# A change to a kernel

A Trainium2 kernel in raw Bass. Each change is traced through the code before it is run; then its result is given, and at the end why.

## The inputs

From the reference program:

~~~python
kernel_name = 'mk_audio_tower_d1_tok_audfeat2048_r4_aa2db9'
~~~

The reference program's inputs, by name, type and shape:

~~~text
x: float32 [64, 750, 1]
L0_tok_W: float32 [512, 128]
L0_tok_b: float32 [512]
L0_attn_Wq: float32 [512, 512]
L0_attn_Wk: float32 [512, 512]
L0_attn_Wv: float32 [512, 512]
L0_attn_Wo: float32 [512, 512]
L0_ffn_w_gate_up: float32 [4096, 512]
L0_ffn_w_down: float32 [512, 2048]
~~~

## The kernel

This version passes the check below. Parts that the changes do not touch are left out, as marked.

~~~python
from contextlib import ExitStack
import concourse.bass as bass
from concourse import mybir
F32 = mybir.dt.float32
F32R = mybir.dt.float32r
ALU = mybir.AluOpType
ACT = mybir.ActivationFunctionType
AX_X = mybir.AxisListType.X
P = 128
B, SEQ = 64, 750
PATCH, STRIDE = 128, 64
NPOS = len(range(0, SEQ - PATCH + 1, STRIDE))
TOK = NPOS * B
NT = TOK // P
D, H, HD = 512, 16, 32
KT = D // P
NG, GB, NQ = 2, 32, 4
# ... lines 18 to 22 left out
BR = 32
EPS = 1e-5
BIG = 3.4028234663852886e38
CUTS = {"ident": P, "cosk": NT * HD, "sink": NT * HD, "cosq": NT * HD, "sinq": NT * HD,
        "band": NPOS * NPOS, "rank": NPOS}
CONSTS = sum(CUTS.values())
QUADRANTS = [[(0, n) for n in range(0, 4)], [(0, n) for n in range(4, 8)],
             [(g, n) for g in range(2) for n in (8, 9)],
             [(1, n) for n in range(0, 4)], [(1, n) for n in range(4, 8)]]
PROJECT = [("k", 0), ("q", 0), ("k", 1), ("q", 1), ("k", 2), ("q", 2), ("v", 0), ("v", 1), ("v", 2),
# ... lines 33 to 40 stand in the diff
WO = [1, 0, 2, 4, 3]
POOL_SCORES = [(0, 5), (0, 7), (0, 9), (1, 5), (1, 7)]
POOL_VALUES = [(0, 9), (0, 8), (1, 8), (1, 7), (1, 4)]
# ... lines 44 to 51 stand in the diff
A, Z = 0, 1
FIRST, TILES = (0, 2), (2, 3)
GATE = (((5, 0), (6, 0)), ((5, 0), (7, 0)))
UP = (((5, 2 * P), (6, 2 * P)), ((6, 0), (0, 0)))
# ... lines 56 to 63 stand in the diff
def audio_tower(nc, patches, w_tok, b_tok, w_k, w_q, w_v, w_o, w_ffn, consts, regroup, out):
    ctx = ExitStack()
    with ctx:
        def sb(name, shape, dt=F32, stack=ctx):
            return stack.enter_context(nc.sbuf_tensor(name, shape, dt))
        def sem(name):
            return ctx.enter_context(nc.semaphore(name))
        def f32(ap):
            return ap.bitcast(F32)
        ps = ctx.enter_context(nc.psum_tensor("ps", [P, 8, 512], F32))
        const = sb("const", [P, CONSTS])
        at, cut = 0, {}
        for name, width in CUTS.items():
# ... lines 77 to 86 stand in the diff
        neghalf = sb("neghalf", [P, 1])
# ... lines 88 to 94 stand in the diff
        ob = sb("ob", [P, 3, D])
        silu = sb("silu", [P, 2, 3 * P])
        rot_mem = ExitStack()
        rot_cos = sb("rot_cos", [P, 2, D], F32, rot_mem)
        rot_sin = sb("rot_sin", [P, 2, D], F32, rot_mem)
        rot = sb("rot", [P, ROT, D], F32, rot_mem)
        v_out = sb("v_out", [P, 2, D], F32, rot_mem)
        rot_mem.close()
        gu = sb("gu", [P, 2, 3 * P])
        hT = sb("hT", [P, 2, 2, 3 * P], F32R)
        sb("fill", [P, (4 + ROT + 2) * D - 6 * P - 12 * P])
# ... lines 106 to 119 stand in the diff
        rowv = sb("rowv", [P, 2, NPOS, HQ])
# ... lines 121 to 126 stand in the diff
        v_gone = [sem(f"v_gone{n}") for n in range(2)]
# ... lines 128 to 136 stand in the diff
        xnT_mm, xT_hi, xT_lo = sem("xnT_mm"), sem("xT_hi"), sem("xT_lo")
        project_mm, rot_read, rot_sum, v_sb = sem("project_mm"), sem("rot_read"), sem("rot_sum"), sem("v_sb")
        score_pool, score_sum = sem("score_pool"), sem("score_sum")
        exp_in, exp_out = sem("exp_in"), sem("exp_out")
        probs, pv_dve, pv_pool, pv_mm = sem("probs"), sem("pv_dve"), sem("pv_pool"), sem("pv_mm")
        attn_hi, attn_lo, wo_mm = sem("attn_hi"), sem("attn_lo"), sem("wo_mm")
        wgu_hi, wgu_lo, wd_hi, wd_lo, gu_mm, silu_done, gu_prod, hT_hi, hT_lo, down_mm, out_sb = (
            [sem(f"{n}_{p}") for p in "ab"] for n in
            ("wgu_hi", "wgu_lo", "wd_hi", "wd_lo", "gu_mm", "silu_done", "gu_prod", "hT_hi", "hT_lo", "down_mm", "out_sb"))
        dve_step = sem("dve_step")
        def repeated(ap, dim, n):
            ap = ap.unsqueeze(dim)
            return ap.broadcast_to([n if d == dim else size for d, size in enumerate(ap.shape)])
        def mm3(pe, dst, lhs, rhs, first, last):
            for n, (a, b) in enumerate(((0, 0), (0, 1), (1, 0))):
                ins = pe.matmul(dst, lhs[a], rhs[b], start=first and n == 0, stop=last and n == 2)
            return ins
        def rotated(eng, g, i):
            for t in ((0, 1, 2), (3, 4, 2))[g][:i // 4 + 1]:
                eng.wait_ge(dma_kq[t], 16 * 2 * len({group for group, _ in QUADRANTS[t]}))
        def values_arrived(eng, g):
            eng.wait_ge(dma_v[g], 16 * 3)
        def rotation_done(eng):
            for buffer in range(ROT):
                eng.wait_ge(rot_gone[buffer], 64 * len(range(buffer, len(ROTATE), ROT)))
            for buffer in range(2):
# ... lines 163 to 177 stand in the diff
                                     v_all[:, g, 0:i + 1].rearrange("p j (h d) -> p j h d", d=HD),
                                     repeated(pr[:, i, :, 0:i + 1].rearrange("p h j -> p j h"), 3, HD), ALU.mult)
        def value_number(item):
            return sum((k in POOL_VALUES) == (item in POOL_VALUES) for k in VALUES[:VALUES.index(item) + 1])
        def stage_count(p, i, slot):
            before = 1 + p * NB // SLOTS
            return i * (16 // SLOTS) + (16 * (before + 1) - slot * (16 // SLOTS))
        def store(eng, t, q, buffer):
            g, i = QUADRANTS[t][q]
            eng.dma_start(out[GB * g:GB * (g + 1), i, :], ob[GB * q:GB * (q + 1), buffer, :]).then_inc(dma_out, 16)
# ... lines 188 to 199 stand in the diff
                for q, (g, i) in enumerate(QUADRANTS[t]):
                    sp.dma_start(regroup["kqv".index(x), g, :, :, i, :].rearrange("h b n -> b h n"),
                                 buffer[GB * q:GB * (q + 1)].rearrange("p (h n) -> p h n", h=NQ)).then_inc(done, 16)
            def enter(x, t, g, done):
                dst = {"k": k_all, "q": q_all, "v": v_all}[x]
                own = [i for group, i in QUADRANTS[t] if group == g]
                at = slice(own[0], own[-1] + 1)
                sp.dma_start(dst[:, g, at, :], regroup["kqv".index(x), g].rearrange("h b i n -> (h b) i n")[:, at, :])\
                  .then_inc(done, 16)
            def pair(t):
                items = [ROTATE.index((x, t)) for x in "kq"]
                for n in items:
                    sp.wait_ge(rot_sum, n + 1)
                    leave(ROTATE[n][0], t, rot[:, n % ROT], rot_gone[n % ROT])
                for n in items:
                    sp.wait_ge(rot_gone[n % ROT], 64 * (n // ROT + 1))
                    for g in sorted({g for g, _ in QUADRANTS[t]}):
                        enter(ROTATE[n][0], t, g, dma_kq[t])
            def value_out(t):
                sp.wait_ge(v_sb, t + 1)
                leave("v", t, v_out[:, t % 2], v_gone[t % 2])
            def value_in(t):
                sp.wait_ge(v_gone[t % 2], 64 * (t // 2 + 1))
                for g in sorted({g for g, _ in QUADRANTS[t]}):
                    enter("v", t, g, dma_v[g])
            def block_load(i):
                slot = i % SLOTS
                sp.dma_start(stage[:, slot, 0:FW], w_ffn[i]).then_inc(dma_stage[slot], 16)
            def tile_out(p, u, quarters):
                sp.wait_ge(out_sb[p], u + 1)
                for q in quarters:
                    store(sp, FIRST[p] + u, q, u)
# ... lines 232 to 253 stand in the diff
            with sp.Fori(0, NB // SLOTS - 1) as n:
                for u in range(SLOTS):
                    sp.wait_ge(wgu_lo[A], SLOTS * n + (u + 1))
                    sp.wait_ge(wd_lo[A], SLOTS * n + (u + 1))
                    sp.dma_start(stage[:, u, 0:FW], w_ffn[bass.ds(SLOTS * n + (SLOTS + u), 1)].rearrange("o p n -> (o p) n"))\
                      .then_inc(dma_stage[u], 16)
            for i in range(SLOTS):
                sp.wait_ge(wgu_lo[A], NB - SLOTS + i + 1)
                sp.wait_ge(wd_lo[A], NB - SLOTS + i + 1)
# ... lines 263 to 265 left out
            with sp.Fori(0, NB // SLOTS - 1) as n:
                for u in range(SLOTS):
                    sp.wait_ge(wgu_lo[Z], SLOTS * n + (u + 1))
                    sp.wait_ge(wd_lo[Z], SLOTS * n + (u + 1))
                    sp.dma_start(stage[:, u, 0:FW], w_ffn[bass.ds(SLOTS * n + (SLOTS + u), 1)].rearrange("o p n -> (o p) n"))\
                      .then_inc(dma_stage[u], 16)
            for u in range(TILES[Z]):
                tile_out(Z, u, range(NQ // 2))
            sp.wait_ge(dma_out, 16 * NQ * NT)
        @block.gpsimd
# ... lines 276 to 289 stand in the diff
                pool.tensor_tensor(rs0[:, t], var[:, t], neghalf[:, :], ALU.pow).then_inc(ln_pow, 1)
            def rotation_sum(n):
                pool.wait_ge(rot_read, n + 1)
                if n >= ROT:
                    pool.wait_ge(rot_gone[n % ROT], 64 * (n // ROT))
                pool.tensor_tensor(rot[:, n % ROT], rot_cos[:, n % 2], rot_sin[:, n % 2], ALU.add).then_inc(rot_sum, 1)
            def scores(g, i):
                rotated(pool, g, i)
                key_products(pool, g, i).then_inc(score_pool, 1)
            def values(g, i):
                pool.wait_ge(probs, 1 + [m[0] == g and i in range(*m[2]) for m in MASKED].index(True))
# ... lines 301 to 306 left out
            def lo_down(i, ring, slot, p=A):
                pool.wait_ge(wd_hi[p], i + 1)
                low(wd[:, ring, 1], stage[:, slot, 2 * KT * P:FW], wd[:, ring, 0], wd_lo[p])
            def lo_block(i, slot):
                lo_gu(i, slot)
# ... lines 312 to 343 stand in the diff
            values(0, 8)
            rotation_sum(9)
            lo_gu(0, 0)
            power(LN2[1])
            power(LN2[0])
# ... lines 349 to 370 left out
                    lo_down(SLOTS * n + u, u % 2, u, p=Z)
        @block.scalar
        def _(act):
            def split_hi(dst, src, done):
# ... lines 375 to 402 stand in the diff
                act.activation(pr[:, part], pr[:, part], ACT.Exp).then_inc(exp_out, 1)
            def hi_attn(u):
                act.wait_ge(pv_mm, VALUES.index((UNITS[u][0], UNITS[u][3][-1])) + 1)
                a, b = UNITS[u][2]
                split_hi(xT[:, 0, :, columns(u)],
                         ps[:, UNIT_BANK[u], :].rearrange("p (k n) -> p k n", k=KT)[:, :, GB * a:GB * b], attn_hi)
            def hi_gu(p, i, ring, slot):
                act.wait_ge(dma_stage[slot], stage_count(p, i, slot))
                split_hi(wgu[:, ring, 0], stage[:, slot, 0:2 * KT * P], wgu_hi[p])
            def hi_down(p, i, ring, slot):
                split_hi(wd[:, ring, 0], stage[:, slot, 2 * KT * P:FW], wd_hi[p])
            act.wait_ge(dma_pat, 16)
            split_hi(pat[:, 0], pat_raw[:, :], pat_hi)
# ... lines 416 to 449 stand in the diff
            act.wait_ge(neghalf_set, 1)
            act.activation(warm[:, :], neghalf[:, :], ACT.Silu)
            hi_attn(0)
# ... lines 453 to 456 left out
            def ffn_step(p, i, u, first=False, next_gu=True, next_down=True):
# ... lines 458 to 461 left out
                act.activation(silu[:, ring, cols], ps[:, gate, at:at + P * TILES[p]], ACT.Silu).then_inc(silu_done[p], 1)
# ... lines 463 to 519 left out
        def _(dve):
            steps = [0]
            def step(ins):
# ... lines 523 to 539 stand in the diff
                step(dve.tensor_tensor(rstd[:, t], rs0[:, t], rs2[:, t], ALU.mult))
                if n >= 2:
                    dve.wait_ge(xnT_mm, n - 1)
# ... lines 543 to 549 stand in the diff
                                  f32(xT[:, 0, :, cols]), ALU.subtract).then_inc(xT_lo, 1)
            def low_attn(u):
                a, b = UNITS[u][2]
                dve.wait_ge(attn_hi, u + 1)
                dve.tensor_tensor(xT[:, 1, :, columns(u)],
                                  ps[:, UNIT_BANK[u], :].rearrange("p (k n) -> p k n", k=KT)[:, :, GB * a:GB * b],
                                  f32(xT[:, 0, :, columns(u)]), ALU.subtract).then_inc(attn_lo, 1)
            def rotate(x, t):
                n, at = ROTATE.index((x, t)), PROJECT.index((x, t))
# ... lines 559 to 570 stand in the diff
                    dve.wait_ge(score_pool, POOL_SCORES.index((g, i)) + 1)
                else:
                    rotated(dve, g, i)
                    step(key_products(dve, g, i))
                dve.tensor_reduce(sm[:, i, :, 0:i + 1].rearrange("p h j -> p j h"),
                                  products(i).rearrange("p j (h d) -> p j h d", d=HD),
                                  AX_X, ALU.add).then_inc(score_sum, 1)
            def rows(x, part):
                return x[:, slice(*part)].rearrange("p i h j -> p (i h) j")
            def softmax_in(n):
                g, masked, part = SOFTMAX[n]
                if masked:
                    mask(part)
                else:
                    dve.wait_ge(score_sum, NPOS * g + part[1])
# ... lines 586 to 590 left out
                dve.scalar_tensor_tensor(rows(pr, part), rows(sm, part), -BIG, repeated(flat, 2, NPOS),
                                         ALU.max, ALU.subtract).then_inc(exp_in, 1)
            def softmax_out(n):
                g, masked, part = SOFTMAX[n]
# ... lines 595 to 598 left out
                last = dve.tensor_tensor(rows(pr, part), rows(pr, part), repeated(inverse, 2, NPOS), ALU.mult)
                if masked:
                    last.then_inc(probs, 1)
# ... lines 602 to 613 left out
            def mask(part):
# ... lines 615 to 617 left out
                step(dve.tensor_tensor(rows(sm, part), rows(sm, part), rows(keep, part), ALU.min))
            def values(g, *queries):
                values_arrived(dve, g)
                for i in queries:
                    dve.wait_ge(probs, 1 + [m[0] == g and i in range(*m[2]) for m in MASKED].index(True))
# ... lines 623 to 667 stand in the diff
            rotate("k", 3)
            softmax_out(0)
            heavy_keys()
# ... lines 671 to 784 left out
        @block.tensor
        def _(pe):
            pe.wait_ge(share_set, 1)
# ... lines 788 to 803 stand in the diff
                        pe.wait_ge(v_sb, t + 1)
                    else:
                        pe.wait_ge(rot_read, ROTATE.index(n) + 1)
                if stage == "unit":
                    pe.wait_ge(attn_lo, n + 1)
                if stage == "wo":
                    pe.wait_ge(ln_mv, LN2[n] + 1)
                if stage == "norm":
                    pe.wait_ge(xT_lo, n + 1)
            def transposes(n, last):
                pe.wait_ge(xn_ready, n + 1)
                if last:
                    read_out(*last)
# ... lines 817 to 839 stand in the diff
                for i in queries:
                    pe.wait_ge(pv_pool if (g, i) in POOL_VALUES else pv_dve, value_number((g, i)))
                    dst = ps[:, UNIT_BANK[u], :].rearrange("p (k q b) -> p k q b", k=KT, q=NQ)[:, :, QUADRANTS[t].index((g, i))]
                    for j in range(i + 1):
# ... lines 844 to 872 stand in the diff
            transposes(LN2[1], ("unit", 0))
            transposes(LN2[0], ("unit", 1))
            def gate_up(p, i, ring):
                pe.wait_ge(wgu_lo[p], i + 1)
                at = P * FIRST[p]
                for up, (bank, col) in enumerate((GATE[p][ring], UP[p][ring])):
                    if p == Z and up and isinstance(i, int) and i == 1:
                        pe.wait_ge(out_sb[A], 1)
                    for k in range(KT):
                        w = D * up + P * k
                        ins = mm3(pe, ps[:, bank, col:col + P * TILES[p]], [wgu[:, ring, a, w:w + P] for a in range(2)],
                                  [xT[:, a, k, at:at + P * TILES[p]] for a in range(2)], k == 0, k == KT - 1)
                    ins.then_inc(gu_mm[p], 1)
            def down(p, i, ring, first=False, last=False):
                pe.wait_ge(hT_lo[p], i + 1)
                pe.wait_ge(wd_lo[p], i + 1)
                for u in range(TILES[p]):
                    ins = mm3(pe, ps[:, DOWN[p][u], :], [hT[:, ring, a, P * u:P * (u + 1)] for a in range(2)],
                              [wd[:, ring, a] for a in range(2)], first, last)
                    if last:
                        ins.then_inc(down_mm[p], 1)
                if not last:
                    ins.then_inc(down_mm[p], 1)
# ... lines 896 to 936 left out
def lay_out(x, L0_tok_W, L0_tok_b, L0_attn_Wq, L0_attn_Wk, L0_attn_Wv, L0_attn_Wo, L0_ffn_w_gate_up, L0_ffn_w_down):
# ... lines 938 to 947 left out
    scale = f(1.0) / np.sqrt(f(HD))
    inv_freq = f(1.0) / f(10000.0) ** (np.arange(0, HD, 2, dtype=f) / f(HD))
    angle = (np.arange(NPOS, dtype=f)[:, None] * inv_freq[None, :]).astype(f)
    cos, sin = np.cos(angle).astype(f), np.sin(angle).astype(f)
    cos, sin = np.concatenate([cos, cos], axis=1), np.concatenate([-sin, sin], axis=1)
    rows = np.array([[i for _, i in tile] for tile in QUADRANTS]).T.repeat(GB, axis=0)
# ... lines 954 to 958 left out
    consts = np.concatenate([np.asarray(tables[n]).astype(f) for n in CUTS], axis=1)
# ... lines 960 to 977 left out
~~~

## The check

Each version is built for the chip and then run in the instruction-level simulator with its race detector on. The run must end, and the outputs must be finite and agree with the reference within bounds. A version can fail by a data race, a semaphore race, a deadlock, NaN or inf, wrong values, a read of memory that it has not written, or a refusal by the build. The simulator fills memory that was never written with NaN and refuses most reads of bytes that still belong to an earlier tile. The race detector takes semaphore waits and drains, with what follows from them, as order. Queue order serves between TensorE's matmuls and transposes, except in the row-tile case below; on another engine it does not order a compute instruction's write after an earlier compute instruction's read, whatever the distance. It also counts as data races, when nothing orders them, two engines on one PSUM bank and 32-partition quadrant, reads included; two matmuls from different row tiles of one tiling mode into one bank and quadrant; and two Pool instructions in which different Q7 cores both read or both write the same 16 partitions, the cores being counted from each operand's start partition. A wait on an engine's compute instruction covers its earlier compute instructions. Most reads of SBUF or PSUM bytes last written under another tensor's name are refused, padding included.

## Change 1, to the kernel above

~~~diff
--- before.py
+++ after.py
@@ -33,8 +33,12 @@
            ("k", 3), ("q", 3), ("k", 4), ("q", 4), ("v", 3), ("v", 4)]
 ROTATE = [item for item in PROJECT if item[0] != "v"]
 ROT = 4
-NORMS = [(0, t) for t in range(NT)] + [(1, t) for t in (1, 0, 2, 4, 3)]
-LN2 = {t: n for n, (ln, t) in enumerate(NORMS) if ln == 1}
+EMBED_BANK = [0, 1, 3, 6, 5]
+FOLD = [(x, part) for x in "kqv" for part in ("matrix", "row")]
+FOLD_BANK = [7, 2, 4, 5, 0, 1]
+RSTD = [(0, 2), (2, 3), (3, 5)]
+NORMS = [1, 0, 2, 4, 3]
+LN2 = {t: n for n, t in enumerate(NORMS)}
 UNITS = [(0, 1, (0, 4), (7, 6, 5, 4)), (0, 0, (0, 4), (3, 2, 1, 0)), (0, 2, (0, 2), (9, 8)),
          (1, 2, (2, 4), (9, 8)), (1, 4, (0, 4), (7, 6, 5, 4)), (1, 3, (0, 4), (3, 2, 1, 0))]
 VALUES = [(unit[0], i) for unit in UNITS for i in unit[3]]
@@ -44,8 +48,7 @@
 SOFTMAX = [(0, 0, (0, 10)), (0, 1, (0, 8)), (0, 1, (8, 10)),
            (1, 0, (0, 10)), (1, 1, (0, 10))]
 MASKED = [step for step in SOFTMAX if step[1] == 1]
-LN1_BANK = [5, 6]
-PROJECT_BANK = [7, 0, 1, 2, 3, 4]
+PROJECT_BANK = dict(zip(PROJECT, (0, 1, 7, 2, 3, 4, 6, 5, 7, 2, 3, 4, 7, 0, 1)))
 UNIT_BANK = [5, 6, 2, 3, 4, 2]
 WO_BANK = {1: 0, 0: 1, 2: 7, 4: 3, 3: 7}
 LN2_BANK = {1: 5, 0: 6, 2: 4, 4: 2, 3: 3}
@@ -56,8 +59,7 @@
 DOWN = ((0, 1), (2, 3, 4))
 SLOTS = 4
 def ln_bank(n):
-    ln, t = NORMS[n]
-    return LN2_BANK[t] if ln else LN1_BANK[n % 2]
+    return LN2_BANK[NORMS[n]]
 def columns(unit):
     _, t, (a, b), _ = UNITS[unit]
     return slice(P * t + GB * a, P * t + GB * b)
@@ -77,10 +79,18 @@
             cut[name] = const[:, at:at + width]
             at += width
         stage = sb("stage", [P, 4, 2048])
-        wvo = sb("wvo", [P, 2, KT, D], F32R)
+        wo = sb("wo", [P, 2, KT, D], F32R)
+        folded_mem = ExitStack()
+        fold = sb("fold", [P, 3, 2, D], F32R, folded_mem)
+        fold_row = sb("fold_row", [P, 3, D], F32R, folded_mem)
+        pat = sb("pat", [P, 2, TOK], F32R, folded_mem)
+        share = sb("share", [P, P], F32R, folded_mem)
+        folded_mem.close()
         xT = sb("xT", [P, 2, KT, TOK], F32R)
+        xn = sb("xn", [P, 2, D])
         h = sb("h", [P, NT, D])
-        xn = sb("xn", [P, 2, D])
+        centre = sb("centre", [P, 2, 2])
+        centre_stats = sb("centre_stats", [P, 2, 6])
         stats = sb("stats", [P, NT, 6])
         mv = sb("mv", [P, NT, 2])
         var = sb("var", [P, NT, 1])
@@ -88,7 +98,9 @@
         warm = sb("warm", [P, 1])
         rs0, rs1, rs2, rstd = (sb(n, [P, NT, 1]) for n in ("rs0", "rs1", "rs2", "rstd"))
         qk_mem = ExitStack()
-        wkq = [sb(n, [P, 2, KT, D], F32R, qk_mem) for n in ("wk", "wq")]
+        wkv = sb("wkv", [P, 2, KT, D], F32R, qk_mem)
+        wq = sb("wq", [P, 2, KT, D], F32R, qk_mem)
+        wx = [wkv, wq, wkv, wo]
         qk_mem.close()
         wgu = sb("wgu", [P, 2, 2, 2 * KT * P], F32R)
         wd = sb("wd", [P, 2, 2, D], F32R)
@@ -106,14 +118,16 @@
         k_all, q_all, v_all = (sb(n, [P, NG, NPOS, DH]) for n in ("k_all", "q_all", "v_all"))
         embed_mem = ExitStack()
         pat_raw = sb("pat_raw", [P, TOK], F32, embed_mem)
-        pat = sb("pat", [P, 2, TOK], F32R, embed_mem)
         wtok_raw = sb("wtok_raw", [P, D], F32, embed_mem)
+        bias_raw = sb("bias_raw", [2 * BR, D], F32, embed_mem)
+        share_raw = sb("share_raw", [P, P], F32, embed_mem)
+        wtok_mid = sb("wtok_mid", [P, D], F32, embed_mem)
+        bias_mid = sb("bias_mid", [2 * BR, D], F32, embed_mem)
         wtok = sb("wtok", [P, 2, D], F32R, embed_mem)
-        bias_raw = sb("bias_raw", [2 * BR, D], F32, embed_mem)
-        bias_hi = sb("bias_hi", [2 * BR, D], F32R, embed_mem)
         bias = sb("bias", [2 * BR, D], F32R, embed_mem)
-        share_raw = sb("share_raw", [2 * BR, P], F32, embed_mem)
-        share = sb("share", [2 * BR, P], F32R, embed_mem)
+        sb("gap", [P, 1280], F32, embed_mem)
+        wtokT = sb("wtokT", [P, 2, KT, P], F32R, embed_mem)
+        biasT = sb("biasT", [P, KT, 2, 2, BR], F32R, embed_mem)
         embed_mem.close()
         prod = sb("prod", [P, NPOS * (NPOS + 1) // 2, DH])
         sm, pr, keep = (sb(n, [P, NPOS, HQ, NPOS]) for n in ("sm", "pr", "keep"))
@@ -121,6 +135,7 @@
         hvy = sb("hvy", [P, 3, HQ, NPOS])
         hvm = sb("hvm", [P, 2, HQ])
         dma_pat, dma_tok, dma_bias, dma_const = sem("dma_pat"), sem("dma_tok"), sem("dma_bias"), sem("dma_const")
+        dma_ident, dma_wk = sem("dma_ident"), sem("dma_wk")
         dma_stage = [sem(f"dma_stage{n}") for n in range(4)]
         rot_gone = [sem(f"rot_gone{n}") for n in range(ROT)]
         dma_kq = [sem(f"dma_kq{t}") for t in range(NT)]
@@ -128,9 +143,11 @@
         dma_v = [sem(f"dma_v{g}") for g in range(NG)]
         dma_out = sem("dma_out")
         pat_hi, pat_lo, wtok_hi, wtok_lo = sem("pat_hi"), sem("pat_lo"), sem("wtok_hi"), sem("wtok_lo")
-        wkq_hi, wkq_lo = [sem("wk_hi"), sem("wq_hi")], [sem("wk_lo"), sem("wq_lo")]
+        w_hi, w_lo = [[sem(f"w{x}_{part}") for x in "kqvo"] for part in ("hi", "lo")]
         wq_lo_late = sem("wq_lo_late")
-        wvo_hi, wvo_lo = sem("wvo_hi"), sem("wvo_lo")
+        mid_set, midT_mm, midT_hi, midT_lo = sem("mid_set"), sem("midT_mm"), sem("midT_hi"), sem("midT_lo")
+        fold_mm, fold_hi, fold_lo = sem("fold_mm"), sem("fold_hi"), sem("fold_lo")
+        h_mv, h_var, h_pow, h_rstd = sem("h_mv"), sem("h_var"), sem("h_pow"), sem("h_rstd")
         share_set, neghalf_set = sem("share_set"), sem("neghalf_set")
         bias_high, bias_low = sem("bias_high"), sem("bias_low")
         tok_mm, h_sb, ln_mv, ln_var, ln_pow, xn_ready = (sem(n) for n in ("tok_mm", "h_sb", "ln_mv", "ln_var", "ln_pow", "xn_ready"))
@@ -163,15 +180,19 @@
                 eng.wait_ge(v_gone[buffer], 64 * len(range(buffer, NT, 2)))
         def products(i):
             return prod[:, i * (i + 1) // 2:(i + 1) * (i + 2) // 2]
-        def kq_split(eng, x, k):
+        def split_done(eng, x, k):
             if x == 1 and k >= KT - 2:
-                eng.wait_ge(wkq_lo[1], KT - 2)
+                eng.wait_ge(w_lo[1], KT - 2)
                 eng.wait_ge(wq_lo_late, k - (KT - 3))
             else:
-                eng.wait_ge(wkq_lo[x], k + 1)
+                eng.wait_ge(w_lo[x], k + 1)
         def key_products(eng, g, i):
             if g:
                 eng.wait_ge(pv_mm, VALUES.index((g - 1, i)) + 1)
+            else:
+                eng.wait_ge(tok_mm, NT)
+                if i >= 8:
+                    eng.wait_ge(fold_mm, len(FOLD))
             return eng.tensor_tensor(products(i), repeated(q_all[:, g, i], 1, i + 1), k_all[:, g, 0:i + 1], ALU.mult)
         def value_products(eng, g, i):
             return eng.tensor_tensor(products(i).rearrange("p j (h d) -> p j h d", d=HD),
@@ -188,12 +209,14 @@
         block = ctx.enter_context(nc.Block())
         @block.sync
         def _(sp):
+            sp.dma_start(wtok_raw[:, :], w_tok).then_inc(dma_tok, 16)
+            sp.dma_start(cut["ident"], consts[:, 0:P]).then_inc(dma_ident, 16)
             sp.dma_start(pat_raw[:, :], patches).then_inc(dma_pat, 16)
-            sp.dma_start(wtok_raw[:, :], w_tok).then_inc(dma_tok, 16)
             sp.dma_start(bias_raw[:, :], b_tok.broadcast_to([2 * BR, D])).then_inc(dma_bias, 16)
-            sp.dma_start(stage[:, 0, :], w_k).then_inc(dma_stage[0], 16)
-            sp.dma_start(const[:, :], consts).then_inc(dma_const, 16)
+            sp.dma_start(stage[:, 0, 0:1024], w_k[:, 0:1024]).then_inc(dma_wk, 16)
+            sp.dma_start(stage[:, 0, 1024:2048], w_k[:, 1024:2048]).then_inc(dma_stage[0], 16)
             sp.dma_start(stage[:, 1, :], w_q).then_inc(dma_stage[1], 16)
+            sp.dma_start(const[:, P:CONSTS], consts[:, P:CONSTS]).then_inc(dma_const, 16)
             sp.dma_start(stage[:, 2, :], w_v).then_inc(dma_stage[2], 16)
             sp.dma_start(stage[:, 3, :], w_o).then_inc(dma_stage[3], 16)
             def leave(x, t, buffer, done):
@@ -232,22 +255,22 @@
             pair(0)
             pair(1)
             for x in range(2):
-                kq_split(sp, x, KT - 1)
+                split_done(sp, x, KT - 1)
                 block_load(x)
             pair(2)
+            sp.wait_ge(w_lo[2], KT)
+            block_load(2)
             value_out(0)
             value_out(1)
             value_in(0)
             value_in(1)
             value_out(2)
             value_in(2)
-            sp.wait_ge(wvo_lo, KT)
-            block_load(2)
             value_out(3)
             value_in(3)
             value_out(4)
             value_in(4)
-            sp.wait_ge(wvo_lo, 2 * KT)
+            sp.wait_ge(w_lo[3], KT)
             block_load(3)
             pair(3)
             pair(4)
@@ -276,14 +299,18 @@
         def _(pool):
             def low(dst, src, hi, done):
                 pool.tensor_tensor(dst, src, f32(hi), ALU.subtract).then_inc(done, 1)
-            def lo_kq(x, k):
-                pool.wait_ge(wkq_hi[x], k + 1)
-                low(wkq[x][:, 1, k], stage[:, x, D * k:D * (k + 1)], wkq[x][:, 0, k], wkq_lo[x])
-            def lo_vo(n, k):
-                pool.wait_ge(wvo_hi, KT * n + k + 1)
-                low(wvo[:, 1, k], stage[:, 2 + n, D * k:D * (k + 1)], wvo[:, 0, k], wvo_lo)
+            def lo_w(x, k):
+                pool.wait_ge(w_hi[x], k + 1)
+                low(wx[x][:, 1, k], stage[:, x, D * k:D * (k + 1)], wx[x][:, 0, k], w_lo[x])
+            def h_power(n):
+                part = slice(*RSTD[n])
+                pool.wait_ge(h_mv, RSTD[n][1])
+                pool.tensor_scalar(var[:, part], mv[:, part, 1:2], EPS, None, ALU.add).then_inc(h_var, 1)
+                pool.wait_ge(h_var, n + 1)
+                pool.tensor_tensor(rs0[:, part, 0], var[:, part, 0], neghalf[:, :].broadcast_to([P, part.stop - part.start]),
+                                   ALU.pow).then_inc(h_pow, 1)
             def power(n):
-                t = NORMS[n][1]
+                t = NORMS[n]
                 pool.wait_ge(ln_mv, n + 1)
                 pool.tensor_scalar(var[:, t], mv[:, t, 1:2], EPS, None, ALU.add).then_inc(ln_var, 1)
                 pool.wait_ge(ln_var, n + 1)
@@ -312,32 +339,25 @@
                 lo_down(i - 1, (slot + 1) % 2, (slot - 1) % SLOTS)
             pool.memset(neghalf[:, :], -0.5).then_inc(neghalf_set, 1)
             pool.wait_ge(neghalf_set, 1)
-            power(0)
-            lo_kq(0, 0)
-            power(1)
-            lo_kq(0, 1)
-            lo_kq(0, 2)
-            power(2)
-            lo_kq(0, 3)
+            pool.wait_ge(pat_hi, 1)
+            low(pat[:, 1], pat_raw[:, :], pat[:, 0], pat_lo)
+            pool.wait_ge(wtok_hi, 1)
+            low(wtok[:, 1], wtok_raw[:, :], wtok[:, 0], wtok_lo)
+            h_power(0)
             for k in range(KT - 2):
-                lo_kq(1, k)
-            for n in range(3):
+                lo_w(1, k)
+            h_power(1)
+            for n in range(6):
                 rotation_sum(n)
-            power(3)
-            rotation_sum(3)
-            power(4)
-            lo_vo(0, 0)
-            rotation_sum(4)
-            lo_vo(0, 1)
-            rotation_sum(5)
-            lo_vo(0, 2)
-            lo_vo(0, 3)
+            for k in range(KT):
+                lo_w(2, k)
             scores(0, 5)
+            h_power(2)
             scores(0, 7)
             scores(0, 9)
             rotation_sum(6)
             for k in range(KT):
-                lo_vo(1, k)
+                lo_w(3, k)
             values(0, 9)
             rotation_sum(7)
             rotation_sum(8)
@@ -375,28 +395,31 @@
                 act.activation(dst, src, ACT.Copy).then_inc(done, 1)
             def embedded(t):
                 act.wait_ge(tok_mm, t + 1)
-                act.activation(h[:, t], ps[:, t, :], ACT.Copy).then_inc(h_sb, 1)
-            def hi_kq(x, k):
-                act.wait_ge(dma_stage[x], 16)
-                split_hi(wkq[x][:, 0, k], stage[:, x, D * k:D * (k + 1)], wkq_hi[x])
-            def hi_vo(n):
-                act.wait_ge(dma_stage[2 + n], 16)
-                if n == 1:
-                    act.wait_ge(project_mm, len(PROJECT))
-                    act.wait_ge(wvo_lo, KT)
-                for k in range(KT):
-                    split_hi(wvo[:, 0, k], stage[:, 2 + n, D * k:D * (k + 1)], wvo_hi)
+                act.activation(h[:, t], ps[:, EMBED_BANK[t], :], ACT.Copy).then_inc(h_sb, 1)
+            def hi_w(x, k):
+                if x == 0 and k < KT // 2:
+                    act.wait_ge(dma_wk, 16)
+                else:
+                    act.wait_ge(dma_stage[x], 16)
+                if x == 2:
+                    act.wait_ge(fold_mm, 2)
+                split_hi(wx[x][:, 0, k], stage[:, x, D * k:D * (k + 1)], w_hi[x])
+            def hi_fold(n):
+                x, part = "kqv".index(FOLD[n][0]), FOLD[n][1]
+                act.wait_ge(fold_mm, n + 1)
+                split_hi(fold[:, x, 0] if part == "matrix" else fold_row[:, x], ps[:, FOLD_BANK[n], :], fold_hi)
             def hi_xT(n):
-                t = NORMS[n][1]
+                t = NORMS[n]
                 act.wait_ge(xnT_mm, n + 1)
                 split_hi(xT[:, 0, :, P * t:P * (t + 1)],
                          ps[:, ln_bank(n), :].rearrange("p (k n) -> p k n", k=KT), xT_hi)
             def values_out(t):
                 n = PROJECT.index(("v", t))
                 act.wait_ge(project_mm, n + 1)
+                act.wait_ge(h_rstd, 1 + [t in range(*part) for part in RSTD].index(True))
                 if t >= 2:
                     act.wait_ge(v_gone[t % 2], 64 * (t // 2))
-                act.activation(v_out[:, t % 2], ps[:, PROJECT_BANK[n % len(PROJECT_BANK)], :], ACT.Copy).then_inc(v_sb, 1)
+                act.activation(v_out[:, t % 2], ps[:, PROJECT_BANK["v", t], :], ACT.Copy, scale=rstd[:, t]).then_inc(v_sb, 1)
             def exponential(n):
                 part = slice(*SOFTMAX[n][2])
                 act.wait_ge(exp_in, n + 1)
@@ -416,34 +439,43 @@
             act.wait_ge(dma_tok, 16)
             split_hi(wtok[:, 0], wtok_raw[:, :], wtok_hi)
             act.wait_ge(dma_bias, 16)
-            split_hi(bias_hi[:, :], bias_raw[:, :], bias_high)
+            split_hi(bias[:, :], bias_raw[:, :], bias_high)
+            act.wait_ge(midT_mm, 1)
+            split_hi(wtokT[:, 0], ps[:, 5, :].rearrange("p (k n) -> p k n", k=KT), midT_hi)
+            hi_w(0, 0)
+            hi_w(0, 1)
+            act.wait_ge(midT_mm, 2)
+            split_hi(biasT[:, :, :, 0], ps[:, 6, 0:2 * BR * KT].rearrange("p (k a n) -> p k a n", k=KT, a=2), midT_hi)
+            hi_w(0, 2)
+            hi_w(0, 3)
             embedded(0)
             embedded(1)
-            hi_kq(0, 0)
-            hi_kq(0, 1)
+            hi_w(1, 0)
+            hi_w(1, 1)
+            hi_fold(0)
+            hi_w(1, 2)
+            hi_w(1, 3)
+            hi_fold(1)
             embedded(2)
-            hi_kq(0, 2)
-            hi_kq(0, 3)
+            hi_fold(2)
+            hi_fold(3)
+            for k in range(KT):
+                hi_w(2, k)
             embedded(3)
-            hi_xT(0)
             embedded(4)
-            hi_kq(1, 0)
-            hi_kq(1, 1)
-            hi_xT(1)
-            hi_kq(1, 2)
-            hi_kq(1, 3)
-            hi_xT(2)
-            hi_vo(0)
-            hi_xT(3)
-            hi_xT(4)
-            for t in range(NT - 2):
+            hi_fold(4)
+            hi_fold(5)
+            for t in range(3):
+                values_out(t)
+            act.wait_ge(dma_stage[3], 16)
+            for k in range(KT):
+                split_hi(wo[:, 0, k], stage[:, 3, D * k:D * (k + 1)], w_hi[3])
+            for t in range(3, NT):
                 values_out(t)
             exponential(0)
             exponential(1)
             exponential(2)
-            for t in range(NT - 2, NT):
-                values_out(t)
-            hi_vo(1)
+            act.wait_ge(fold_mm, len(FOLD))
             hi_gu(A, 0, 0, 0)
             hi_down(A, 0, 0, 0)
             hi_gu(A, 1, 1, 1)
@@ -523,17 +555,44 @@
                 steps[0] += 1
                 ins.then_inc(dve_step, 1)
                 dve.wait_ge(dve_step, steps[0])
+            def h_statistics(t):
+                dve.wait_ge(h_sb, t + 1)
+                step(dve.bn_stats(stats[:, t], h[:, t]))
+                dve.bn_aggr(mv[:, t], stats[:, t]).then_inc(h_mv, 1)
+            def h_scale(n):
+                part = slice(*RSTD[n])
+                dve.wait_ge(h_pow, n + 1)
+                step(dve.tensor_tensor(rs1[:, part], var[:, part], rs0[:, part], ALU.mult))
+                step(dve.tensor_tensor(rs1[:, part], rs1[:, part], rs0[:, part], ALU.mult))
+                step(dve.tensor_scalar(rs2[:, part], rs1[:, part], -0.5, 1.5, ALU.mult, ALU.add))
+                dve.tensor_tensor(rstd[:, part], rs0[:, part], rs2[:, part], ALU.mult).then_inc(h_rstd, 1)
+                dve.wait_ge(h_rstd, n + 1)
+            def centred(dst, src, n, rows):
+                step(dve.bn_stats(centre_stats[0:rows, n], src))
+                step(dve.bn_aggr(centre[0:rows, n], centre_stats[0:rows, n]))
+                dve.tensor_scalar(dst, src, centre[0:rows, n, 0:1], None, ALU.subtract).then_inc(mid_set, 1)
+            def lo_w(x, k, done):
+                dve.wait_ge(w_hi[x], k + 1)
+                dve.tensor_tensor(wx[x][:, 1, k], stage[:, x, D * k:D * (k + 1)], f32(wx[x][:, 0, k]), ALU.subtract)\
+                   .then_inc(done, 1)
+            def lo_fold(n):
+                x, part = "kqv".index(FOLD[n][0]), FOLD[n][1]
+                dve.wait_ge(fold_hi, n + 1)
+                if part == "matrix":
+                    dve.tensor_tensor(fold[:, x, 1], ps[:, FOLD_BANK[n], :], f32(fold[:, x, 0]), ALU.subtract)\
+                       .then_inc(fold_lo, 1)
+                else:
+                    half = slice(2 * BR, 4 * BR)
+                    dve.tensor_tensor(fold_row[half, x], ps[half, FOLD_BANK[n], :], f32(fold_row[half, x]), ALU.subtract)\
+                       .then_inc(fold_lo, 1)
             def statistics(n):
-                ln, t = NORMS[n]
-                if ln == 0:
-                    dve.wait_ge(h_sb, t + 1)
-                else:
-                    dve.wait_ge(wo_mm, WO.index(t) + 1)
-                    step(dve.tensor_tensor(h[:, t], ps[:, WO_BANK[t], :], h[:, t], ALU.add))
+                t = NORMS[n]
+                dve.wait_ge(wo_mm, WO.index(t) + 1)
+                step(dve.tensor_tensor(h[:, t], ps[:, WO_BANK[t], :], h[:, t], ALU.add))
                 step(dve.bn_stats(stats[:, t], h[:, t]))
                 dve.bn_aggr(mv[:, t], stats[:, t]).then_inc(ln_mv, 1)
             def normalise(n):
-                t = NORMS[n][1]
+                t = NORMS[n]
                 dve.wait_ge(ln_pow, n + 1)
                 step(dve.tensor_scalar(rs1[:, t], var[:, t], rs0[:, t], rs0[:, t], ALU.mult, ALU.mult))
                 step(dve.tensor_scalar(rs2[:, t], rs1[:, t], -0.5, 1.5, ALU.mult, ALU.add))
@@ -543,7 +602,7 @@
                 dve.tensor_scalar(xn[:, n % 2], h[:, t], mv[:, t, 0:1], rstd[:, t],
                                   ALU.subtract, ALU.mult).then_inc(xn_ready, 1)
             def low(n):
-                t = NORMS[n][1]
+                t = NORMS[n]
                 cols = slice(P * t, P * (t + 1))
                 dve.wait_ge(xT_hi, n + 1)
                 dve.tensor_tensor(xT[:, 1, :, cols], ps[:, ln_bank(n), :].rearrange("p (k n) -> p k n", k=KT),
@@ -559,12 +618,13 @@
                 dve.wait_ge(project_mm, at + 1)
                 if n >= 2:
                     dve.wait_ge(rot_sum, n - 1)
-                src = ps[:, PROJECT_BANK[at % len(PROJECT_BANK)], :].rearrange("p (h a d) -> p h a d", h=H, a=2)
-                cos, sin = (cut[f + x][:, HD * t:HD * (t + 1)].rearrange("p (a d) -> p a d", a=2) for f in ("cos", "sin"))
-                by_cos, by_sin = (f[:, n % 2].rearrange("p (h a d) -> p h a d", h=H, a=2) for f in (rot_cos, rot_sin))
-                dve.tensor_tensor(by_cos, src, repeated(cos, 1, H), ALU.mult)
-                for a in range(2):
-                    last = dve.tensor_tensor(by_sin[:, :, a], src[:, :, 1 - a], repeated(sin[:, a], 1, H), ALU.mult)
+                src = ps[:, PROJECT_BANK[x, t], :].rearrange("p (h d) -> p h d", h=H)
+                cos, sin = (cut[f + x][:, HD * t:HD * (t + 1)] for f in ("cos", "sin"))
+                by_cos, by_sin = (f[:, n % 2].rearrange("p (h d) -> p h d", h=H) for f in (rot_cos, rot_sin))
+                dve.scalar_tensor_tensor(by_cos, src, rstd[:, t], repeated(cos, 1, H), ALU.mult, ALU.mult)
+                for a, b in ((slice(0, HD // 2), slice(HD // 2, HD)), (slice(HD // 2, HD), slice(0, HD // 2))):
+                    last = dve.scalar_tensor_tensor(by_sin[:, :, a], src[:, :, b], rstd[:, t], repeated(sin[:, a], 1, H),
+                                                    ALU.mult, ALU.mult)
                 last.then_inc(rot_read, 1)
             def scores(g, i):
                 if (g, i) in POOL_SCORES:
@@ -623,45 +683,52 @@
                     value_products(dve, g, i).then_inc(pv_dve, 1)
             step(dve.memset(share_raw[:, :], 1 / BR))
             dve.tensor_copy(share[:, :], share_raw[:, :]).then_inc(share_set, 1)
-            dve.wait_ge(pat_hi, 1)
-            dve.tensor_tensor(pat[:, 1], pat_raw[:, :], f32(pat[:, 0]), ALU.subtract).then_inc(pat_lo, 1)
-            dve.wait_ge(wtok_hi, 1)
-            dve.tensor_tensor(wtok[:, 1], wtok_raw[:, :], f32(wtok[:, 0]), ALU.subtract).then_inc(wtok_lo, 1)
+            dve.memset(sm[:, :, :, :], -BIG)
+            dve.wait_ge(dma_tok, 16)
+            centred(wtok_mid[:, :], wtok_raw[:, :], 0, P)
+            dve.wait_ge(dma_bias, 16)
+            centred(bias_mid[:, :], bias_raw[:, :], 1, 2 * BR)
             dve.wait_ge(bias_high, 1)
-            dve.tensor_copy(bias[0:BR], f32(bias_hi[0:BR])).then_inc(bias_low, 1)
-            dve.tensor_tensor(bias[BR:2 * BR], bias_raw[BR:2 * BR], f32(bias_hi[BR:2 * BR]), ALU.subtract)\
-               .then_inc(bias_low, 1)
-            dve.memset(sm[:, :, :, :], -BIG)
-            statistics(0)
-            statistics(1)
-            normalise(0)
-            statistics(2)
-            normalise(1)
-            low(0)
-            low(1)
-            normalise(2)
-            for k in range(KT - 2, KT):
-                dve.wait_ge(wkq_hi[1], k + 1)
-                dve.tensor_tensor(wkq[1][:, 1, k], stage[:, 1, D * k:D * (k + 1)], f32(wkq[1][:, 0, k]), ALU.subtract)\
-                   .then_inc(wq_lo_late, 1)
-            low(2)
+            dve.tensor_tensor(bias[BR:2 * BR], bias_raw[BR:2 * BR], f32(bias[BR:2 * BR]), ALU.subtract).then_inc(bias_low, 1)
+            dve.wait_ge(midT_hi, 1)
+            dve.tensor_tensor(wtokT[:, 1], ps[:, 5, :].rearrange("p (k n) -> p k n", k=KT), f32(wtokT[:, 0]), ALU.subtract)\
+               .then_inc(midT_lo, 1)
+            lo_w(0, 0, w_lo[0])
+            lo_w(0, 1, w_lo[0])
+            dve.wait_ge(midT_hi, 2)
+            dve.tensor_tensor(biasT[:, :, :, 1], ps[:, 6, 0:2 * BR * KT].rearrange("p (k a n) -> p k a n", k=KT, a=2),
+                              f32(biasT[:, :, :, 0]), ALU.subtract).then_inc(midT_lo, 1)
+            lo_w(0, 2, w_lo[0])
+            lo_w(0, 3, w_lo[0])
+            h_statistics(0)
+            h_statistics(1)
+            lo_fold(0)
+            lo_w(1, 2, wq_lo_late)
+            lo_w(1, 3, wq_lo_late)
+            lo_fold(1)
+            h_scale(0)
+            lo_fold(2)
             dve.wait_ge(dma_const, 16)
             rotate("k", 0)
+            lo_fold(3)
+            h_statistics(2)
             rotate("q", 0)
+            h_scale(1)
             rotate("k", 1)
-            statistics(3)
             rotate("q", 1)
-            statistics(4)
-            normalise(3)
             rotate("k", 2)
-            normalise(4)
             rotate("q", 2)
             for i in range(4):
                 scores(0, i)
-            low(3)
-            low(4)
-            for i in range(4, 8):
-                scores(0, i)
+            h_statistics(3)
+            h_statistics(4)
+            scores(0, 4)
+            h_scale(2)
+            scores(0, 5)
+            lo_fold(4)
+            scores(0, 6)
+            lo_fold(5)
+            scores(0, 7)
             scores(0, 8)
             scores(0, 9)
             softmax_in(0)
@@ -788,16 +855,23 @@
             pe.wait_ge(wtok_hi, 1)
             def embed(t):
                 tokens = [pat[:, a, P * t:P * (t + 1)] for a in range(2)]
-                pe.matmul(ps[:, t, :], tokens[0], wtok[:, 0], start=True, stop=False)
+                dst = ps[:, EMBED_BANK[t], :]
+                if t == 3:
+                    pe.wait_ge(midT_lo, 2)
+                if t == 4:
+                    pe.wait_ge(fold_lo, 4)
+                pe.matmul(dst, tokens[0], wtok[:, 0], start=True, stop=False)
                 pe.wait_ge(pat_lo, 1)
-                pe.matmul(ps[:, t, :], tokens[1], wtok[:, 0], start=False, stop=False)
+                pe.matmul(dst, tokens[1], wtok[:, 0], start=False, stop=False)
                 pe.wait_ge(wtok_lo, 1)
-                pe.matmul(ps[:, t, :], tokens[0], wtok[:, 1], start=False, stop=False)
-                pe.wait_ge(bias_low, 2)
-                pe.matmul(ps[:, t, :], share[:, :], bias[:, :], start=False, stop=True).then_inc(tok_mm, 1)
+                pe.matmul(dst, tokens[0], wtok[:, 1], start=False, stop=False)
+                pe.wait_ge(bias_low, 1)
+                pe.matmul(dst, share[0:2 * BR, :], bias[:, :], start=False, stop=True).then_inc(tok_mm, 1)
             def read_out(stage, n):
                 if stage == "embedding":
                     pe.wait_ge(h_sb, n + 1)
+                if stage == "fold":
+                    pe.wait_ge(fold_lo, FOLD.index(n) + 1)
                 if stage == "projection":
                     x, t = n
                     if x == "v":
@@ -817,23 +891,34 @@
                 for k in range(KT):
                     ins = pe.transpose(ps[:, ln_bank(n), P * k:P * (k + 1)], xn[:, n % 2, P * k:P * (k + 1)], cut["ident"])
                 ins.then_inc(xnT_mm, 1)
-            def project(n):
-                x, t = PROJECT[n]
-                w = wvo if x == "v" else wkq["kq".index(x)]
-                bank = PROJECT_BANK[n % len(PROJECT_BANK)]
-                if n >= len(PROJECT_BANK):
-                    read_out("projection", PROJECT[n - len(PROJECT_BANK)])
-                elif bank < NT:
-                    read_out("embedding", bank)
-                pe.wait_ge(xT_lo, t + 1)
+            def fold_matrix(x, last):
+                dst = ps[:, FOLD_BANK[2 * x], :]
+                if last:
+                    read_out(*last)
+                pe.wait_ge(midT_lo, 1)
                 for k in range(KT):
-                    if x == "v":
-                        pe.wait_ge(wvo_lo, k + 1)
-                    else:
-                        kq_split(pe, "kq".index(x), k)
-                    ins = mm3(pe, ps[:, bank, :], [xT[:, a, k, P * t:P * (t + 1)] for a in range(2)],
-                              [w[:, a, k] for a in range(2)], k == 0, k == KT - 1)
-                ins.then_inc(project_mm, 1)
+                    split_done(pe, x, k)
+                    ins = mm3(pe, dst, [wtokT[:, a, k] for a in range(2)], [wx[x][:, a, k] for a in range(2)],
+                              k == 0, k == KT - 1)
+                ins.then_inc(fold_mm, 1)
+            def fold_bias(x, last):
+                dst = ps[:, FOLD_BANK[2 * x + 1], :]
+                if last:
+                    read_out(*last)
+                pe.wait_ge(midT_lo, 2)
+                for k in range(KT):
+                    for a in range(2):
+                        ins = pe.matmul(dst, biasT[:, k].rearrange("p a s n -> p (a s n)"), wx[x][:, a, k],
+                                        start=k == 0 and a == 0, stop=k == KT - 1 and a == 1)
+                ins.then_inc(fold_mm, 1)
+            def project(x, t, last):
+                n = "kqv".index(x)
+                dst = ps[:, PROJECT_BANK[x, t], :]
+                read_out(*last)
+                pe.wait_ge(fold_lo, 2 * n + 1)
+                mm3(pe, dst, [pat[:, a, P * t:P * (t + 1)] for a in range(2)], [fold[:, n, a] for a in range(2)], True, False)
+                pe.wait_ge(fold_lo, 2 * n + 2)
+                pe.matmul(dst, share[:, :], fold_row[:, n], start=False, stop=True).then_inc(project_mm, 1)
             def value_sums(u, last):
                 g, t, (a, b), queries = UNITS[u]
                 read_out(*last)
@@ -844,29 +929,52 @@
                         ins = pe.matmul(dst, products(i)[:, j], cut["ident"], start=j == 0, stop=j == i)
                     ins.then_inc(pv_mm, 1)
             def project_out(t, units, last):
-                pe.wait_ge(wvo_lo, 2 * KT)
+                pe.wait_ge(w_lo[3], KT)
                 pe.wait_ge(attn_lo, units)
                 read_out(*last)
                 for k in range(KT):
                     ins = mm3(pe, ps[:, WO_BANK[t], :], [xT[:, a, k, P * t:P * (t + 1)] for a in range(2)],
-                              [wvo[:, a, k] for a in range(2)], k == 0, k == KT - 1)
+                              [wo[:, a, k] for a in range(2)], k == 0, k == KT - 1)
                 ins.then_inc(wo_mm, 1)
-            for t in range(4):
-                embed(t)
-            pe.wait_ge(dma_const, 16)
-            transposes(0, None)
+            pe.wait_ge(dma_ident, 16)
+            pe.wait_ge(mid_set, 1)
+            for k in range(KT):
+                ins = pe.transpose(ps[:, 5, P * k:P * (k + 1)], wtok_mid[:, P * k:P * (k + 1)], cut["ident"])
+            ins.then_inc(midT_mm, 1)
+            pe.wait_ge(mid_set, 2)
+            for k in range(KT):
+                ins = pe.transpose(ps[:, 6, 2 * BR * k:2 * BR * (k + 1)], bias_mid[:, P * k:P * (k + 1)],
+                                   cut["ident"][0:2 * BR, 0:2 * BR])
+            ins.then_inc(midT_mm, 1)
+            embed(0)
+            embed(1)
+            fold_matrix(0, None)
+            fold_bias(0, None)
+            embed(2)
+            fold_matrix(1, None)
+            project("k", 0, ("embedding", 0))
+            pe.wait_ge(midT_lo, 1)
+            fold_bias(1, None)
+            project("q", 0, ("embedding", 1))
+            project("k", 1, ("fold", ("k", "matrix")))
+            project("q", 1, ("fold", ("k", "row")))
+            project("k", 2, ("embedding", 2))
+            project("q", 2, ("fold", ("q", "matrix")))
+            embed(3)
             embed(4)
-            transposes(1, None)
-            project(0)
-            transposes(2, ("norm", 0))
-            for n in range(1, 6):
-                project(n)
-            transposes(3, ("norm", 1))
-            transposes(4, ("norm", 2))
-            for n in range(6, len(PROJECT)):
-                project(n)
-            value_sums(0, ("norm", 4))
-            value_sums(1, ("norm", 3))
+            fold_matrix(2, ("projection", ("k", 0)))
+            fold_bias(2, ("projection", ("q", 0)))
+            project("v", 0, ("embedding", 3))
+            project("v", 1, ("embedding", 4))
+            project("v", 2, ("projection", ("k", 1)))
+            project("k", 3, ("projection", ("q", 1)))
+            project("q", 3, ("projection", ("k", 2)))
+            project("k", 4, ("projection", ("q", 2)))
+            project("q", 4, ("projection", ("v", 2)))
+            project("v", 3, ("fold", ("v", "matrix")))
+            project("v", 4, ("fold", ("v", "row")))
+            value_sums(0, ("projection", ("v", 1)))
+            value_sums(1, ("projection", ("v", 0)))
             project_out(1, 1, ("projection", ("v", 3)))
             project_out(0, 2, ("projection", ("v", 4)))
             value_sums(2, ("projection", ("k", 3)))
~~~

### Trace

1. The diff, in order.
- Tables: EMBED_BANK, FOLD, FOLD_BANK and RSTD are new. NORMS keeps only the five LN2 tiles, and PROJECT_BANK becomes a dict.
- Memory: `wo` replaces `wvo`. `folded_mem` (fold, fold_row, pat, share) is closed under xT and xn. `wkv` is shared by k and v. `embed_mem` is rebuilt with `gap`, `wtokT` and `biasT`.
- Semaphores: dma_ident, dma_wk, w_hi/w_lo, mid_set, midT_*, fold_*, h_*.
- SP: load order changes, w_k and consts are split, and block_load(2) moves.
- Pool: lo_w, h_power and a new order.
- ACT: hi_w, hi_fold and scaled values_out.
- DVE: centred, lo_fold, h_scale, rstd inside rotate, and a new order.
- PE: transposes of centred weights, folded matrices, and projections straight from pat.

2. Does folded_mem fit under its successors? In words: fold 3072, fold_row 1536, pat 1280, share 128, total 6016. xT is 5120 and xn 1024, total 6144. The first xT write is hi_attn(0), behind `act.wait_ge(pv_mm, ...)`. value_sums(0) follows every project on PE, so fold, pat and share have been read. xn is written later still. The overlap is ordered.

3. Is wkv safe to reuse for v? `if x == 2: act.wait_ge(fold_mm, 2)` follows fold_matrix(0) and fold_bias(0), the last readers of k's weights. lo_w(2,k) waits w_hi[2]. This reuse is ordered.

4. PSUM banks. midT uses 5 and 6; embeds use 0, 1, 3, 6, 5. k folds use 7, 2; q folds 4, 5; v folds 0, 1. embed(3) on bank 6 waits midT_lo 2. fold_bias(1) on bank 5 waits midT_lo 2, and embed(4) on bank 5 waits fold_lo 4. project k0 and q0 wait h_sb 1 and 2; k1 and q1 wait fold_lo 1 and 2. q2 on bank 4 waits fold_lo 3. v folds wait rot_read of k0 and q0. v2 on 7 waits k1, k3 on 2 waits q1, q3 on 3 waits k2, k4 on 4 waits q2, q4 on 7 waits v2; v3 and v4 wait fold_lo 5 and 6. Each reuse has its reader's wait.

5. Fold arithmetic. biasT[:, k] has order (a, s, n) = 2*2*32 = 128 stationary columns, with s=0 high and s=1 low. Rows 0..63 sum high plus low, and rows 64..127 duplicate them. lo_fold turns rows 64..127 into the residual. `share` is 1/32 over 128 rows, so the sum returns high + residual. The embedding uses share[0:64] with 32 high and 32 low rows. Scale by rstd is applied in rotate and in values_out. The values are as intended.

6. Any cycle? Pool h_power(2) needs h_mv 5, from DVE after scores(0,3), which needs only dma_kq[0], tok_mm 5 and earlier steps. Pool scores(0,5) before it needs dma_kq[0], dma_kq[1] and tok_mm. DVE h_scale(2) waits h_pow 3, which Pool reaches after scores(0,5). Pool scores(0,9) needs fold_mm 6, which needs w_lo[2] from earlier Pool work. No cycle shows.

7. The embed_mem layout in words per partition from its base: pat_raw 0..640, wtok_raw ..1152, bias_raw ..1664, share_raw ..1792, wtok_mid ..2304, bias_mid ..2816, wtok ..3840, bias ..4352, gap ..5632, wtokT (2*4*128) ..6656, biasT (4*2*2*32 = 512) ..7168. All sizes are multiples of 32 bytes.
NPOS = 10. DH's line is left out, but the regroup with h=NQ of D=512 gives 128, and d=HD gives HQ = 4. prod = 55*128 = 7040 words, then sm 7040..7440. So biasT ends 128 words inside sm. The slice biasT[:, 3] is exactly sm's words 0..127, that is sm rows i = 0..2 and part of i = 3.

8. Products against embed_mem. products(7) is words 3584..4608, below wtokT at 5632. products(8) is 4608..5760 and products(9) 5760..7040; these wait `fold_mm, len(FOLD)`. Indices below 8 wait tok_mm 5, after every reader of the lower buffers. prod is covered, but that guard concerns prod only.

9. First sm access: `dve.memset(sm[:, :, :, :], -BIG)` precedes both `centred` calls. ACT writes biasT after midT_mm 2, which follows mid_set 2 and so the memset. Those accesses are ordered, yet the -BIG in words 7040..7168 is now replaced by biasT data.

10. Next sm access: scores(0,0) on DVE runs tensor_reduce into `sm[:, i, :, 0:i + 1]`, words 7040, 7050, 7060, 7070. Who still reads biasT[:, 3]? On PE, fold_bias(0) and fold_bias(1) precede embed(4), so tok_mm 5 covers them. fold_bias(2) comes after embed(4) and fold_matrix(2), and its k=3 matmul reads all of words 7040..7168.
Does DVE wait for it? For i=0 there is only `eng.wait_ge(tok_mm, NT)` plus dma_kq[0]; the fold_mm wait is taken at i >= 8 only.
Does PE wait for DVE's reduce? fold_bias(2) waits rot_read of q0, midT_lo 2, and through fold_matrix w_lo[2] 4. w_lo[2] follows Pool rotation_sum(5), which follows rot_read 6, before scores(0,0). Nothing orders the reduce with the read either way. scores(0,1), (0,2) and (0,3) write the same stretch likewise, and lo_fold(4), the first DVE wait beyond fold_mm 5, stands after them.

11. Consequence. With Pool still making four low parts after rotation_sum(5), the reduce is likely to land first; the matmul then reads sm's bytes under biasT's name. In the opposite order the write still races the read.

12. Later consequence: softmax_in(0) covers rows 0..9 over all ten j. Entries such as sm[:, 0, 0, 1] were last written as biasT, so they hold another tensor's data instead of -BIG. The reducing lines are left out, but the printed `rows(sm, part)` in the scalar_tensor_tensor reads all of them. This stale read is certain also, but comes after step 10.

13. Weighing: the overlap of 128 words yields an unordered DVE write and PE read on every schedule, met at the v bias fold. A refusal for a foreign name may coincide there, and is certain again at the softmax. The race pair is met first, so a data race is forecast, with the stale read as the close alternative.

Verdict before the run: it fails with a data race (chance of passing: 4 in 100).

### Result

The version failed with a data race.

~~~text
RaceCondition: Single-core race (core 0)
READ(biasT) without proper synchronization with prior op WRITE(sm) which is DVE instruction #56, but this READ is only synchronized with DVE instructions through #54.
Prior Instruction I-1113 : DVE TensorReduce wait:S[dve_step]>=15 out=[dt.float32@sm_set:[[400, 128], [10, 4]]] in=[dt.float32@prod_set:[[7040, 128], [32, 4], [1, 32]]] op=AluOpType.add axis=AxisListType.X  update:S[score_sum]++1
Current Instruction I-1850 :  PE Matmult out=[dt.float32@ps_set+512:[[4096, 128], [1, 512]]] in=[dt.float32r@wkv_set+1536:[[4096, 128], [1, 512]], dt.float32r@biasT_set+384:[[512, 128], [1, 128]]] start_tensor_calc=False stop_tensor_calc=False tile_size=(128, 128) tile_position=(0, 0) 
~~~

## Trying a fix

Steps 7 and 10 found it. I-1850 is the `fold_bias(2)` matmul reading `biasT_set+384`; I-1113 is the `scores(0,0)` reduce, DVE #56, while that read is synchronized only through #54. Cutting `gap` by 128 words ends `biasT` at 7040, where `sm` begins.

~~~diff
--- before.py
+++ after.py
@@ -126,5 +126,5 @@
         wtok = sb("wtok", [P, 2, D], F32R, embed_mem)
         bias = sb("bias", [2 * BR, D], F32R, embed_mem)
-        sb("gap", [P, 1280], F32, embed_mem)
+        sb("gap", [P, 1152], F32, embed_mem)
         wtokT = sb("wtokT", [P, 2, KT, P], F32R, embed_mem)
         biasT = sb("biasT", [P, KT, 2, 2, BR], F32R, embed_mem)
~~~

`wtokT` then spans 5504 to 6528 and `biasT` 6528 to 7040, so neither touches `sm`, and its -BIG entries survive for the softmax. products(7) ends at 4608; products(8) and products(9) still meet the buffers, but both wait for all six folds. No count changes and no space is added. The remaining risk is a second fault in the rewritten schedule that the early stop hid; the banks and waits retraced here show none. Chance of passing: 88 in 100.

The patched version passed the check.

The run confirms that a 1152-word `gap` removes the shared 128 words and that no second fault lay behind them; it was not run on a chip. The patch cures the fault by placement alone: no wait is added, the folds and the new order stay, and nothing of the change is given up. The check refuses most reads of bytes last written under another tensor's name, so the pass bears on the softmax entries as well, beside the output comparison. No other printed overlay needs mending.

## Why change 1 failed

The deciding rule comes from the check: two accesses to the same SBUF bytes on two engines, at least one of them a write, need an order from semaphore waits or drains, with what follows from them. Before the change the whole of `embed_mem` took 5248 words, inside `prod`'s 7040, so `sm` lay under none of it.

A chip would be harmed too: the Trainium skill's architecture overview calls unsynchronised access to the same memory a real hazard, and a reduce landing first changes the v bias fold. Not run on a chip.

The trace in hindsight. Steps 7 and 10 decided it, the first by the layout and the second by the missing order.

Step 10 is false in a detail: it calls `lo_fold(4)` "the first DVE wait beyond fold_mm 5". That call waits `fold_hi` 5, which reaches only `fold_mm` 5; `lo_fold(5)` is the first to reach 6. The race is unaffected.

The result settles that the race is reported ahead of the foreign-name refusal left open in step 13. Step 12's stale read of `sm[:, 0, 0, 1]` was not reached by the failing run and leans partly on left-out softmax lines; the patched version does not have it, since `biasT` no longer touches `sm`.

To carry over. When buffers are laid over a later tensor with a hand-sized filler, add the whole group in words and compare its end with the end of the tensor it is meant to lie under; a wait that guards that tensor need not guard the next one. If the group runs further, the next tensor needs an order too, and it loses whatever was written there before.
